# A change to a kernel

A Trainium2 kernel in Tile. Each change is traced through the code before it is run; then its result is given, and at the end why.

## The reference

~~~python
import numpy as np
import jax
import jax.numpy as jnp
def _softmax(x, axis=-1):
    return jax.nn.softmax(x, axis=axis)
def _gelu(x):
    return jax.nn.gelu(x, approximate=True)
def _silu(x):
    return jax.nn.silu(x)
def _sigmoid(x):
    return jax.nn.sigmoid(x)
def _layernorm(x, axis=-1, eps=1e-05):
    m = jnp.mean(x, axis=axis, keepdims=True)
    v = jnp.var(x, axis=axis, keepdims=True)
    return (x - m) / jnp.sqrt(v + eps)
def _scatter_add(tgt, idx, src, axis=0):
    return tgt.at[idx].add(src)
def _segment_sum(src, seg, n):
    return jax.ops.segment_sum(src, seg, n)
kernel_name = 'mk_gnn_ffn_d1_gnn_r8_dfbb2b'
def setup_inputs(seed: int=0):
    np.random.seed(seed)
    _w = jnp.asarray
    def _rec_inputs():
        import jax
        import jax.numpy as jnp
        _gk = jax.random.key(seed)
        x = -0.0003713 + 1 * jax.random.normal(jax.random.fold_in(_gk, 1), (6250, 256), jnp.float32)
        src = jax.random.randint(jax.random.fold_in(_gk, 2), (100000,), 0, 6250, jnp.int32)
        dst = jnp.minimum((6250 * jax.random.uniform(jax.random.fold_in(_gk, 3), (100000,)) ** 2.0).astype(jnp.int32), 49999)
        _o = jnp.argsort(dst, stable=True)
        src = src[_o]
        dst = dst[_o]
        return (x, src, dst)
    x, src, dst = _rec_inputs()
    def _L0_gnn_setup():
        import jax, jax.numpy as jnp
        import numpy as np
        N, IN_CH, HEADS, OUT_CH, E = (6250, 256, 4, 64, 100000)
        key = jax.random.key(seed)
        k1, k2, k3, k4, k5 = jax.random.split(key, 5)
        x = jax.random.normal(k1, (N, IN_CH), dtype=jnp.float32)
        edge_index = jax.random.randint(k2, (2, E), 0, N, dtype=jnp.int64)
        bw = float(np.sqrt(6.0 / (IN_CH + HEADS * OUT_CH)))
        ba = float(np.sqrt(6.0 / (HEADS + OUT_CH)))
        weight = jax.random.uniform(k3, (IN_CH, HEADS * OUT_CH), jnp.float32, -bw, bw)
        attn_l = jax.random.uniform(k4, (HEADS, OUT_CH), jnp.float32, -ba, ba)
        attn_r = jax.random.uniform(k5, (HEADS, OUT_CH), jnp.float32, -ba, ba)
        return {'x': x, 'edge_index': edge_index, 'weight': weight, 'attn_l': attn_l, 'attn_r': attn_r}
    _L0_gnn_all = _L0_gnn_setup()
    _L0_gnn_in = {k: v for k, v in _L0_gnn_all.items() if k in ('weight', 'attn_l', 'attn_r')}
    del _L0_gnn_all
    def _L0_ffn_setup():
        import jax, jax.numpy as jnp
        import numpy as np
        NUM_EXPERTS = 8
        TOP_K = 2
        B, S, D = (8, 1024, 256)
        def _moe(tokens, router_w, w1, b1, w2, b2):
            N = tokens.shape[0]
            E = router_w.shape[0]
            logits = tokens.astype(jnp.float32) @ router_w.astype(jnp.float32).T
            probs = jax.nn.softmax(logits, axis=-1)
            rw, re = jax.lax.top_k(probs, TOP_K)
            if TOP_K > 1:
                rw = rw / jnp.maximum(rw.sum(-1, keepdims=True), 1e-12)
            rw = rw.astype(tokens.dtype)
            combine = jnp.zeros((N, E), tokens.dtype).at[jnp.arange(N)[:, None], re].set(rw)
            out = tokens
            for e in range(E):
                h = jax.nn.gelu(tokens @ w1[e] + b1[e], approximate=False)
                y = h @ w2[e] + b2[e]
                out = out + combine[:, e:e + 1] * y
            return out
        key = jax.random.key(seed)
        ks = jax.random.split(key, 4)
        scale = 1.0 / np.sqrt(D).astype(np.float32)
        return {'input_embeddings': jax.random.normal(ks[0], (B, S, D), jnp.float32), 'router_w': jax.random.normal(ks[1], (NUM_EXPERTS, D), jnp.float32) * scale, 'w1': jax.random.normal(ks[2], (NUM_EXPERTS, D, D), jnp.float32) * scale, 'b1': jnp.zeros((NUM_EXPERTS, D), jnp.float32), 'w2': jax.random.normal(ks[3], (NUM_EXPERTS, D, D), jnp.float32) * scale, 'b2': jnp.zeros((NUM_EXPERTS, D), jnp.float32)}
    _L0_ffn_all = _L0_ffn_setup()
    _L0_ffn_in = {k: v for k, v in _L0_ffn_all.items() if k in ('router_w', 'w1', 'b1', 'w2', 'b2')}
    del _L0_ffn_all
    return {'x': x, 'src': src, 'dst': dst, 'L0_gnn_weight': _L0_gnn_in['weight'], 'L0_gnn_attn_l': _L0_gnn_in['attn_l'], 'L0_gnn_attn_r': _L0_gnn_in['attn_r'], 'L0_ffn_router_w': _L0_ffn_in['router_w'], 'L0_ffn_w1': _L0_ffn_in['w1'], 'L0_ffn_b1': _L0_ffn_in['b1'], 'L0_ffn_w2': _L0_ffn_in['w2'], 'L0_ffn_b2': _L0_ffn_in['b2']}
def reference(x, src, dst, L0_gnn_weight, L0_gnn_attn_l, L0_gnn_attn_r, L0_ffn_router_w, L0_ffn_w1, L0_ffn_b1, L0_ffn_w2, L0_ffn_b2):
    import jax
    import jax.numpy as jnp
    def _L0_gnn_ref(x, edge_index, weight, attn_l, attn_r):
        import jax, jax.numpy as jnp
        import numpy as np
        N, IN_CH, HEADS, OUT_CH, E = (6250, 256, 4, 64, 100000)
        heads, out_ch = attn_l.shape
        n = x.shape[0]
        xt = jnp.matmul(x, weight).reshape(-1, heads, out_ch)
        row, col = (edge_index[0], edge_index[1])
        alpha_l = jnp.einsum('ehd,hd->eh', xt[row], attn_l)
        alpha_r = jnp.einsum('ehd,hd->eh', xt[col], attn_r)
        alpha = jax.nn.softmax(jax.nn.leaky_relu(alpha_l + alpha_r, 0.01), axis=1)
        tmp = jnp.einsum('nh,nhd->nd', alpha[:n], xt[col[:n]])
        out = jnp.broadcast_to(tmp[:, None, :], (n, heads, out_ch))
        return out.reshape(n, heads * out_ch)
    def _L0_ffn_ref(input_embeddings, router_w, w1, b1, w2, b2):
        import jax, jax.numpy as jnp
        import numpy as np
        NUM_EXPERTS = 8
        TOP_K = 2
        B, S, D = (8, 1024, 256)
        def _moe(tokens, router_w, w1, b1, w2, b2):
            N = tokens.shape[0]
            E = router_w.shape[0]
            logits = tokens.astype(jnp.float32) @ router_w.astype(jnp.float32).T
            probs = jax.nn.softmax(logits, axis=-1)
            rw, re = jax.lax.top_k(probs, TOP_K)
            if TOP_K > 1:
                rw = rw / jnp.maximum(rw.sum(-1, keepdims=True), 1e-12)
            rw = rw.astype(tokens.dtype)
            combine = jnp.zeros((N, E), tokens.dtype).at[jnp.arange(N)[:, None], re].set(rw)
            out = tokens
            for e in range(E):
                h = jax.nn.gelu(tokens @ w1[e] + b1[e], approximate=False)
                y = h @ w2[e] + b2[e]
                out = out + combine[:, e:e + 1] * y
            return out
        b, s, d = input_embeddings.shape
        tokens = input_embeddings.reshape(b * s, d)
        return _moe(tokens, router_w, w1, b1, w2, b2).reshape(b, s, d)
    edge_index = jnp.stack([src, dst])
    x = x + _L0_gnn_ref(_layernorm(x, axis=-1), edge_index, L0_gnn_weight, L0_gnn_attn_l, L0_gnn_attn_r)
    x = x + _L0_ffn_ref(_layernorm(x, axis=-1)[None], L0_ffn_router_w, L0_ffn_w1, L0_ffn_b1, L0_ffn_w2, L0_ffn_b2)[0]
    return x
_drawn_inputs = setup_inputs
def setup_inputs(seed=0):
    import zlib
    import numpy as np
    out = dict(_drawn_inputs(seed))
    spreads = {'L0_ffn_b1': (0.0, 0.353), 'L0_ffn_b2': (0.0, 0.1)}
    factors = {}
    for name, (base, spread) in spreads.items():
        noise = np.random.default_rng([zlib.crc32(name.encode()), seed]).standard_normal(out[name].shape)
        drawn = base * np.exp(spread * noise) if base else spread * noise
        out[name] = jnp.asarray(drawn.astype(out[name].dtype))
    for name, factor in factors.items():
        out[name] = (out[name] * factor).astype(out[name].dtype)
    return out
~~~

## The kernel

This version passes the check below. Parts that the changes do not touch are left out, as marked.

~~~python
from contextlib import ExitStack
import concourse.bass as bass
import concourse.tile as tile
from concourse import mybir
from concourse.masks import make_identity
from concourse._compat import with_exitstack
from concourse.ap import dram_disjoint_views
FP = mybir.dt.float32
BF = mybir.dt.bfloat16
I32 = mybir.dt.int32
AF = mybir.ActivationFunctionType
ALU = mybir.AluOpType
AX = mybir.AxisListType
PSUM = bass.MemoryType.PSUM
DRAM = bass.MemoryType.DRAM
EPS = 1e-5
@with_exitstack
def kernel_body(
    ctx: ExitStack,
    tc: tile.TileContext,
    x: bass.AP,
    src: bass.AP,
    dst: bass.AP,
    weight: bass.AP,
    attn_l: bass.AP,
    attn_r: bass.AP,
    router_w: bass.AP,
    w1: bass.AP,
    b1: bass.AP,
    w2: bass.AP,
    b2: bass.AP,
    out: bass.AP,
):
    nc = tc.nc
    N, D = x.shape
    H, OC = attn_l.shape
    NE, _, F = w1.shape
    P = 128
    NT = -(-N // P)
    LAST = N - (NT - 1) * P
    GROUPS = [(0, 10), (10, 10), (20, 9), (29, 10), (39, 10)]
    NG = len(GROUPS)
    GT = max(n for _, n in GROUPS)
    DC = D // 128
    FC = F // 128
    HD = H * OC
    PATH = []
    for a in range(NE - 1):
        later = list(range(a + 1, NE))
        first = PATH[-1][1] if PATH and PATH[-1][1] > a else later[0]
        later.remove(first)
        PATH += [(a, b) for b in [first, *later]]
# ... lines 53 to 59 stand in the diff
    MEAN = AR + H
    C = MEAN + 1
    U = D
    ONE = U + OC
    TWO = ONE + NE
    LOG = TWO + NE
# ... lines 66 to 73 stand in the diff
    ps = ctx.enter_context(tc.tile_pool(name="ps", bufs=2, space=PSUM))
    dram = ctx.enter_context(tc.tile_pool(name="dram", bufs=1, space=DRAM))
    ctx.enter_context(tc.manual_schedule())
    def wide(v, n):
        return v.rearrange("p (t k) -> p t k", k=1).to_broadcast([v.shape[0], v.shape[1], n])
    def long(v, n):
# ... lines 80 to 85 stand in the diff
    b2_all = big[:, FC * NE * D : (FC + 1) * NE * D]
    b1_cols = const.tile([128, NE, FC], FP, name="b1_cols")
    count_up = const.tile([128, 128], FP, name="count_up")
    number = const.tile([128, 1], FP, name="number")
# ... lines 90 to 95 stand in the diff
    QUARTER = 32
    own = held.tile([128, DC, QUARTER], FP, name="own")
    al_sb = held.tile([P, 3, H, NT], BF, name="al_sb")
    own_r = held.tile([P, NT, NE], FP, name="own_r")
    huge_b = held.tile([128, 128], BF, name="huge_b")
    ones_b = held.tile([128, 128], BF, name="ones_b")
    before_b = held.tile([P, P], BF, name="before_b")
    order = held.tile([P, NE], FP, name="order")
    pairs = held.tile([P, NPAIR], FP, name="pairs")
    member = held.tile([NS, NE, NPAIR], FP, name="member")
    minus_half = held.tile([P, GT], FP, name="minus_half")
    half_c = const.tile([P, 2], FP, name="half_c")
    eps_c = held.tile([P, 1], FP, name="eps_c")
# ... lines 109 to 118 stand in the diff
    assert NT <= BIG + NOWN + min(NOWN, GROUPS[0][1])
    xd_own = held.tile([P, NOWN * D], FP, name="xd_own")
    def xd(t):
        k, of = (t - NOWN, big) if NOWN <= t < NOWN + BIG else (t % (NOWN + BIG), xd_own)
        return of[:, k * D : (k + 1) * D]
    def x_of(t):
        g = max(k for k in range(NG) if GROUPS[k][0] <= t)
        return xs[g][:, t - GROUPS[g][0], :D]
    work = early.enter_context(tc.tile_pool(name="work", bufs=2))
    small = early.enter_context(tc.tile_pool(name="small", bufs=2))
    def tiny(name, n, bufs=2):
        return small.tile([P, n], FP, name=name, bufs=bufs, tag=name)
    setup = ctx.enter_context(ExitStack())
    first_pool = setup.enter_context(tc.tile_pool(name="setup", bufs=1))
    raw = first_pool.tile([128, DC, HD], FP, name="raw")
    rows = first_pool.tile([NE, D], FP, name="rows")
    att = first_pool.tile([2 * H, OC], FP, name="att")
    edges = [first_pool.tile([NT, P], I32, name=name) for name in ("dst_rows", "src_rows")]
    whole = (NT - 1) * P
    for of in edges:
        nc.vector.memset(of, 0)
    g_last, n_last = GROUPS[-1]
    nc.vector.memset(xs[-1][96:, n_last - 1, :D], 0.0)
    x_v = x[0:whole, :].rearrange("(t p) d -> p t d", p=P)
    for of, e in zip(edges, (dst, src)):
        nc.sync.dma_start(of[: NT - 1, :], e[0:whole].rearrange("(t p) -> t p", p=P))
        nc.sync.dma_start(of[NT - 1 :, :LAST], e[whole:N].rearrange("(t p) -> t p", t=1))
        if e is dst:
            nc.sync.dma_start(xs[0][:, :4, :D], x_v[:, :4, :])
    nc.scalar.dma_start(raw, weight.rearrange("(c p) f -> p c f", p=128))
    nc.scalar.dma_start(rows, router_w)
    for k, a in enumerate((attn_r, attn_l)):
        nc.scalar.dma_start(att[k * H : (k + 1) * H, :], a)
    for g, (t0, n) in enumerate(GROUPS):
        for k in range(0, n, 4):
            m = min(4, NT - 1 - t0 - k, n - k)
            if m > 0 and t0 + k > 0:
                nc.sync.dma_start(xs[g][:, k : k + m, :D], x_v[:, t0 + k : t0 + k + m, :])
    for p0, p1 in ((0, 96), (96, LAST)):
        nc.sync.dma_start(xs[-1][p0:p1, n_last - 1, :D], x[whole + p0 : whole + p1, :])
    for of, pattern, k in ((count_up, [[1, 128]], 0), (number, [[0, 1]], 1)):
        nc.gpsimd.iota(
            of, pattern=pattern, base=0, channel_multiplier=k,
# ... lines 162 to 183 left out
    def turn(of, t0, n):
        blocks = []
        for c in range(DC):
            pt = ps.tile([128, n * P], FP, name="pt", tag="t")
# ... lines 188 to 195 left out
    PARTS = [(0, 12), (12, 12), (24, 12), (36, 13)]
    OWN = [
# ... lines 198 to 250 left out
    for c in range(DC):
        for k in range(H // 2):
            pt = ps.tile([128, 128], FP, name="pt", tag="t")
# ... lines 254 to 267 left out
    for k, (op, by) in enumerate(
        ((ALU.bitwise_and, P - 1), (ALU.logical_shift_right, P.bit_length() - 1))
    ):
        part = edges[0] if k else first_pool.tile([NT, P], I32, name="src_part")
# ... lines 272 to 313 left out
        for k, to in enumerate((member, other)):
# ... lines 315 to 330 left out
    def source_statistics(q):
        t0, n = PARTS[q]
# ... lines 333 to 345 left out
    def back(k):
        q, t0, n = OWN[k]
# ... lines 348 to 354 left out
    def source_end(q):
        t0, n = PARTS[q]
# ... lines 357 to 360 left out
        pa, at = pas.pop(q), slice(t0, t0 + n)
# ... lines 362 to 370 left out
    def root(to, of):
        nc.gpsimd.tensor_scalar(of, of, EPS, None, ALU.add)
        nc.gpsimd.tensor_tensor(to, of, minus_half[:, : of.shape[1]], ALU.pow)
    pxss, sqs, rstd_ds = {}, {}, {}
    def features(g, i, blocks, k):
# ... lines 376 to 382 left out
            pxss[g] = work.tile([P, GROUPS[g][1], C], FP, name="pxs")
            sqs[g] = tiny("sq", GROUPS[g][1], 3)
        pxs = pxss[g]
        nc.scalar.copy(pxs[:, i, :], px)
        junk = work.tile([P, D], FP, name="junk", bufs=1)
        nc.scalar.activation(
            junk, xd(GROUPS[g][0] + i), AF.Square, bias=pxs[:, i, MEAN:], scale=ROOT_D,
            accum_out=sqs[g][:, i : i + 1],
# ... lines 391 to 395 left out
    def look_up(g, i, n):
        if i == 0:
            ags[g] = small.tile([P, GROUPS[g][1], H], FP, name="ag", tag="ag")
        pl = ps.tile([P, n, H, NT], FP, name="pl", tag="m")
        for k in range(n):
            t = GROUPS[g][0] + i + k
            for part in range(3):
                nc.tensor.matmul(
                    pl[:, k, :, :], high_1[:, t * P : (t + 1) * P],
                    al_sb[:, part, :, :], start=(part == 0), stop=False,
                )
            nc.tensor.matmul(
                pl[:, k, :, :], huge_b,
                low_0[:, t : t + 1, :].to_broadcast([P, H, NT]), start=False, stop=True,
            )
        return lambda: nc.vector.tensor_reduce(ags[g][:, i : i + n, :], pl, AX.X, ALU.max)
    exs = {}
    def attend_1(g):
        n = GROUPS[g][1]
        z = small.tile([P, n, H], FP, name="z")
        nc.vector.tensor_tensor(
            z, pxss[g][:, :, AR : AR + H], wide(rstd_ds[g], H), ALU.mult
        )
        nc.vector.tensor_tensor(z, z, ags.pop(g), ALU.add)
        lr = small.tile([P, n, H], FP, name="lr")
        nc.vector.scalar_tensor_tensor(lr, z, 0.01, z, op0=ALU.mult, op1=ALU.max)
        m = tiny("m", n)
        nc.vector.tensor_reduce(m, lr, AX.X, ALU.max)
        nc.vector.tensor_tensor(lr, lr, wide(m, H), ALU.subtract)
        exs[g] = lr
    def exponents(g):
        lr, n = exs[g], GROUPS[g][1]
        ex = small.tile([P, n, H], FP, name="ex")
        nc.scalar.activation(ex, lr, AF.Exp)
        exs[g] = ex
    def attend_2(g):
        ex, n = exs.pop(g), GROUPS[g][1]
        s = tiny("s", n)
        nc.vector.tensor_reduce(s, ex, AX.X, ALU.add)
        nc.vector.reciprocal(s, s)
        nc.vector.tensor_tensor(s, s, rstd_ds.pop(g), ALU.mult)
        alpha = small.tile([P, n, H], FP, name="alpha")
        nc.vector.tensor_tensor(alpha, ex, wide(s, H), ALU.mult)
        exs[g] = alpha
    def attend_3(g, i, n):
        at = slice(i, i + n)
        v = pxss[g][:, at, :AR].rearrange("p t (h k) -> p t h k", k=HB)
        nc.vector.tensor_tensor(
            v, v,
            exs[g][:, at, :].rearrange("p t (h k) -> p t h k", k=1)
            .to_broadcast([P, n, H, HB]), ALU.mult,
        )
        nc.vector.tensor_tensor(v[:, :, 0:2, :], v[:, :, 0:2, :], v[:, :, 2:4, :], ALU.add)
# ... lines 449 to 455 stand in the diff
        row, at, n = xs[g], group(g), GROUPS[g][1]
        def first_of(v, name, one):
            e = small.tile([P, n, NE], FP, name="eq")
            nc.vector.scalar_tensor_tensor(
                e, v, 0.0, long(order, n), op0=ALU.is_ge, op1=ALU.mult
            )
            f = tiny(f"{name}f", n)
            nc.vector.tensor_reduce(f, e, AX.X, ALU.max)
            nc.vector.tensor_tensor(one, long(order, n), wide(f, NE), ALU.is_equal)
            return f
        logits = small.tile([P, n, NE], FP, name="logits")
        one1 = row[:, :, ONE : ONE + NE]
        nc.vector.tensor_tensor(logits, own_r[:, at, :], one1, ALU.add)
        m1 = tiny("m1", n)
        nc.vector.tensor_reduce(m1, logits, AX.X, ALU.max)
        nc.vector.tensor_tensor(logits, logits, wide(m1, NE), ALU.subtract)
        yield
        f1 = first_of(logits, "a", one1)
        yield
        rest = small.tile([P, n, NE], FP, name="rest")
        nc.vector.scalar_tensor_tensor(
            rest, one1, -3e38, logits, op0=ALU.mult, op1=ALU.add
        )
        nc.vector.tensor_reduce(row[:, :, LOG], rest, AX.X, ALU.max)
        nc.vector.tensor_tensor(
            rest, rest, row[:, :, LOG:].to_broadcast([P, n, NE]), ALU.subtract
# ... lines 482 to 500 stand in the diff
            pk[:, 1:, :], ones_b, mine[:, 0:1, :].to_broadcast([P, n, NPAIR]),
            start=True, stop=False,
        )
        nc.tensor.matmul(pk[:, 1:n, :], before_b, mine[:, 1:, :], start=False, stop=False)
        for i in range(1, n):
            nc.tensor.matmul(
                pk[:, i + 1 :, :], ones_b, mine[:, i : i + 1, :].to_broadcast([P, n - i, NPAIR]),
                start=False, stop=(i == n - 1),
# ... lines 509 to 524 stand in the diff
    pace = held.tile([P, 1], FP, name="pace")
    def paced(t, n, of):
        nc.gpsimd.tensor_copy(pace[: of.shape[0]], of)
        for i in range(t, min(t + n, NT)):
            gather(i)
    fillers = {
        1: weights_columns,
        2: pair_tables,
        7: lambda: nc.vector.tensor_tensor(
            low_0[:, :NT, :], long(count_up[:, :NT], NT), wide(low, NT), ALU.not_equal
        ),
        8: lambda: nc.vector.tensor_scalar(
            high_1[:, : NT * P], high_1[:, : NT * P], number, None, ALU.is_equal
        ),
    }
    FEATURES = [
        (g, b, min(4, n - b)) for g, (_, n) in enumerate(GROUPS) for b in range(0, n, 4)
    ]
    def turn_features(k):
        g, b, n = FEATURES[k]
        return turn(xd, GROUPS[g][0] + b, n)
    source_statistics(0)
    for k, (q, t0, n) in enumerate(OWN):
        after = turn(x_of, *OWN[k + 1][1:]) if k + 1 < len(OWN) else turn_features(0)
# ... lines 549 to 564 left out
    def load_experts():
        for c in range(FC):
            nc.sync.dma_start(
                b1_cols[:, :, c : c + 1],
                b1[:, c * 128 : (c + 1) * 128].rearrange("e (p o) -> p e o", o=1),
            )
        for c in range(FC):
            nc.sync.dma_start(
                we2[:, c, :].rearrange("p (e f) -> p e f", f=D),
                w2[:, c * 128 : (c + 1) * 128, :].rearrange("e p f -> p e f"),
            )
    def load_biases():
        nc.sync.dma_start(
            b2_all, bass.AP(tensor=b2.tensor, offset=b2.offset, ap=[[0, 128], [1, NE * D]])
        )
# ... lines 580 to 595 stand in the diff
            pending.pop(0)()
    def tasks(g):
        n = GROUPS[g][1]
        at = {i: [] for i in range(n)}
        def put(i, what):
            at[min(i, n - 1)].append(what)
        if g >= 1:
            f = g - 1
            m = GROUPS[f][1]
            put(1, lambda: attend_1(f))
            put(2, lambda: exponents(f))
            put(2, lambda: attend_2(f))
            for i in range(0, m, 3):
                put(3 + i // 3, lambda i=i: attend_3(f, i, min(3, m - i)))
            steps = route(f)
            for i in range(5):
                put(7 + i // 2, lambda: next(steps))
        if g >= 2:
            f2 = g - 2
            put(1, lambda: rank(f2))
# ... lines 616 to 623 stand in the diff
        if b == 0:
            at = tasks(g)
        after = None
        for j in range(n):
            i = b + j
            features(g, i, blocks, j)
            t = GROUPS[g][0] + i
            if t % 2 == 0 and t + AHEAD < NT:
                paced(t + AHEAD, 2, pxss[g][:, i, :1])
            if j == 0 and k + 1 < len(FEATURES):
# ... lines 634 to 636 left out
                pending.append(look_up(g, i - 1, 2))
            elif i == GROUPS[g][1] - 1:
                pending.append(look_up(g, i, 1))
            if i == GROUPS[g][1] - 1:
                feature_root(g)
                if g == 2:
                    counting()
            for what in at[i]:
                what()
        blocks = after
# ... lines 647 to 655 stand in the diff
    steps = route(z)
    for _ in steps:
        pass
    rank(z)
    ranked(z)
    def keep_on(n):
# ... lines 662 to 669 stand in the diff
    starts = held.tile([P, NPAIR], FP, name="starts")
# ... lines 671 to 703 stand in the diff
                to[:, :, at], steps_b[:, :k, :n], long(of[:, at], k), ALU.is_equal
            )
        nc.vector.tensor_scalar(
            by[:, 0, :, at], of_slice[:, :, at], number, None, ALU.mult
        )
# ... lines 709 to 717 stand in the diff
        nc.vector.tensor_scalar(
            edge[:, k : k + 1], number[:NS], float(TS), float(k * TS), ALU.mult, ALU.add
        )
    has = small.tile([NS, NPAIR], FP, name="has", bufs=1)
    nc.vector.tensor_scalar(has, ends[:NS], edge[:, 0:1], None, ALU.is_gt)
    nc.vector.scalar_tensor_tensor(
        has, starts[:NS], edge[:, 1:2], has, op0=ALU.is_lt, op1=ALU.mult
    )
    nc.vector.scalar_tensor_tensor(
        has, count[:NS], 0.0, has, op0=ALU.is_gt, op1=ALU.mult
    )
    nc.vector.tensor_tensor(member, member, long(has, NE), ALU.mult)
    takes = small.tile([NS, NE], FP, name="takes", bufs=1)
    nc.vector.tensor_reduce(takes, member, AX.X, ALU.max)
    upto = small.tile([NS, NE], FP, name="upto", bufs=1)
    nc.vector.tensor_tensor_scan(upto, takes, takes, zero[:NS], op0=ALU.add, op1=ALU.bypass)
    every = small.tile([NS, 1], BF, name="every", bufs=1)
    nc.vector.tensor_copy(every, upto[:, NE - 1 :])
    pu = ps.tile([NS, 1], FP, name="pu", tag="r")
    nc.tensor.matmul(pu, before_b[:NS, :NS], every, start=True, stop=True)
    fields = small.tile([NS, 2, NE], BF, name="fields", bufs=1)
    nc.vector.tensor_scalar(
        fields[:, 0, :], number[:NS].to_broadcast([NS, NE]), -float(NS - 1), None, ALU.add
    )
    nc.vector.tensor_scalar(fields[:, 1, :], count_up[:NS, :NE], -float(NE), None, ALU.add)
    unit = small.tile([NS, NE], FP, name="unit", bufs=1)
    nc.vector.tensor_scalar(unit, upto, pu, float(2 * NU - 1), ALU.add, ALU.add)
    nc.vector.scalar_tensor_tensor(
        unit, takes, -2.0 * NU, unit, op0=ALU.mult, op1=ALU.add
    )
    is_unit = work.tile([NS, NE, NU], BF, name="is_unit", tag="tT", bufs=4)
    nc.vector.tensor_tensor(
        is_unit, long(count_up[:NS, :NU], NE), wide(unit, NU), ALU.is_equal
    )
    tile_of = small.tile([TS, NS], FP, name="tile_of", bufs=1)
    nc.vector.tensor_copy(tile_of, pi[:, 1, :])
    nc.vector.scalar_tensor_tensor(
        held_by, tile_of, float(P), pi[:, 0, :], op0=ALU.mult, op1=ALU.add
    )
    xrs, toks, norms, w1s, hids = ({} for _ in range(5))
    TOGETHER = [(0, 1)] + [(s, min(2, NS - s)) for s in range(1, NS, 2)]
    def fetch(k):
        s0, n = TOGETHER[k]
        xr = const.tile([TS, 2, R], FP, name="xr", bufs=XR)
        for i in range(n):
            nc.gpsimd.indirect_dma_start(
                out=xr[:, i, :], out_offset=None, in_=table[:, :],
                in_offset=bass.IndirectOffsetOnAxis(
                    ap=held_by[:, s0 + i : s0 + i + 1], axis=0
                ),
            )
        xrs[k] = xr
    XR = 4
    for k in range(3):
        fetch(k)
    pf = ps.tile([1, 2, NU], FP, name="pf2", tag="r")
    for k in range(2):
        for e in range(NE):
            nc.tensor.matmul(
# ... lines 777 to 783 stand in the diff
    nc.vector.tensor_scalar(which[:, 2, :], which[:, 1, :], float(NE - 1), None, ALU.min)
    for_act = const.tile([1, NU], I32, name="for_act")
    nc.vector.tensor_copy(for_act, which[:, 2, :])
    for_pe = const.tile([1, NU, 2], I32, name="for_pe")
    for_dve = const.tile([1, NU, 3], I32, name="for_dve")
    for k, of in ((0, 0), (1, 2)):
        nc.vector.tensor_scalar(for_pe[:, :, k], which[:, of, :], float(D), None, ALU.mult)
    nc.vector.tensor_copy(for_dve[:, :, 0:2], for_pe)
    nc.vector.scalar_tensor_tensor(
# ... lines 793 to 805 stand in the diff
    at_act, at_pe, at_dve, at_sp = {}, {}, {}, {}
    def last(s):
        return min(2 * s + 1 + NPAIR - 1, NU - 1)
    def low_slice(u):
        return min(s for s in range(NS) if last(s) >= u)
    def norm(k):
        s0, n = TOGETHER[k]
        xr = xrs[k]
        xv = xr[:, :n, :D].rearrange("p s (h d) -> p s h d", d=OC)
        nc.vector.tensor_tensor(
            xv, xv,
            xr[:, :n, U : U + OC].rearrange("p s (h d) -> p s h d", h=1)
            .to_broadcast([TS, n, H, OC]),
            ALU.add,
        )
        yield
        stats = late.tile([TS, 2, 6], FP, name="stats2")
        mv = late.tile([TS, 2, 2], FP, name="mv2")
        for i in range(n):
            nc.vector.bn_stats(stats[:, i, :], xr[:, i, :D])
        for i in range(n):
            nc.vector.bn_aggr(mv[:, i, :], stats[:, i, :])
        nm = late.tile([TS, 5, 2], FP, name="nm")
        scale, bias, more, second, log = (nm[:, i, :n] for i in range(5))
        nc.gpsimd.tensor_scalar(mv[:, :n, 1], mv[:, :n, 1], EPS, None, ALU.add)
        nc.gpsimd.tensor_tensor(scale, mv[:, :n, 1], half_c[:, :n], ALU.pow)
        yield
        nc.vector.tensor_tensor(log, scale, xr[:, :n, LOG], ALU.mult)
        nc.vector.scalar_tensor_tensor(
            bias, mv[:, :n, 0], -1.0, scale, op0=ALU.mult, op1=ALU.mult
        )
        nc.vector.tensor_scalar(more, scale, 1.0, None, ALU.add)
        tok = late.tile([TS, 2, D], FP, name="tok")
        for i in range(2):
            if i < n:
                nc.scalar.activation(
                    tok[:, i, :], xr[:, i, :D], AF.Identity, bias=bias[:, i : i + 1],
                    scale=scale[:, i : i + 1],
# ... lines 844 to 846 left out
        nc.scalar.activation(second, log, AF.Tanh, scale=0.5)
        for i in range(2):
            if i < n:
                s = s0 + i
                nc.scalar.activation(
                    acc[:, s * D : (s + 1) * D], xr[:, i, :D], AF.Identity,
                    bias=bias[:, i : i + 1], scale=more[:, i : i + 1],
# ... lines 854 to 856 left out
        nc.vector.tensor_tensor(
            xr[:, :n, TWO : TWO + NE], xr[:, :n, TWO : TWO + NE],
# ... lines 859 to 861 left out
        for i in range(n):
            to = (s0 + i) * (NE + 1)
# ... lines 864 to 868 left out
    def turn_slice(s):
        tok = toks.pop(s)
        pt = ps.tile([128, DC, TS], FP, name="pt2", tag="t")
# ... lines 872 to 876 left out
    def name_units(u):
        n = min(LOADS, NU - u)
        why = "sums of at most one entry each"
        for engine, of, to, k in (
            (ENGINES.SP, for_act[0:1, u : u + n], at_sp, 4),
            (ENGINES.Activation, for_act[0:1, u : u + n], at_act, 1),
            (ENGINES.PE, for_pe[0:1, u : u + n, :].rearrange("o u k -> o (u k)"), at_pe, 2),
            (ENGINES.DVE, for_dve[0:1, u : u + n, :].rearrange("o u k -> o (u k)"), at_dve, 3),
        ):
            _, vals = nc.values_load_multi_w_load_instructions(
                of, engines=[engine], min_val=0, max_val=NS * D,
                skip_runtime_bounds_check_because=why,
            )
            if k == 4:
                for i in range(n):
                    to[u + i] = nc.s_assert_within(vals[i], 0, NE - 1, skip_runtime_bounds_check_because=why)
                continue
            for i in range(n):
                a, b = low_slice(u + i), min((u + i) // 2, NS - 1)
                bounds = {
                    1: [(0, NE - 1)],
                    2: [(a * D, b * D), (0, (NE - 1) * D)],
                    3: [
                        (a * D, b * D), (0, (NE - 1) * D),
# ... lines 901 to 903 left out
                to[u + i] = [
# ... lines 905 to 909 left out
    def fill(u):
        w = late.tile([128, DC * F], FP, name="w", bufs=6)
        nc.sync.dma_start(
            w.rearrange("p (c f) -> p c f", f=F),
            w1_v[bass.ds(at_sp[u], 1), :, :, :].rearrange("o p c f -> (o p) c f"),
        )
        w1s[u] = w
    def first(u):
        w = w1s.pop(u)
        ph = ps.tile([128, FC, TS], FP, name="ph", tag="m")
        rows_at = at_pe[u][0]
        for j in range(FC):
            for c in range(DC):
                nc.tensor.matmul(
                    ph[:, j, :], w[:, c * F + j * 128 : c * F + (j + 1) * 128],
                    tokT[:, bass.ds(rows_at + c * TS, TS)],
                    start=(c == 0), stop=(c == DC - 1),
                )
        hid = late.tile([128, FC, TS], FP, name="hid", bufs=LAG + 2)
        for j in range(FC):
            nc.scalar.activation(
                hid[:, j, :], ph[:, j, :], AF.Gelu, bias=b1_cols[:, :, j][:, bass.ds(at_act[u][0], 1)]
            )
        hids[u] = hid
    def second(u):
        hid = hids.pop(u)
        py = ps.tile([TS, D], FP, name="py", tag="px")
        for j in range(FC):
            nc.tensor.matmul(
                py, hid[:, j, :], we2[:, j, bass.ds(at_pe[u][1], D)],
                start=(j == 0), stop=(j == FC - 1),
            )
        to = acc[:, bass.ds(at_dve[u][0], D)]
        share = shares[:, bass.ds(at_dve[u][2], 1)]
# ... lines 944 to 953 stand in the diff
    name_units(0)
    for u in range(4):
        fill(u)
    norms = [norm(k) for k in range(2)]
    def go_on(k, n):
        for _ in range(n):
            next(norms[k], None)
    go_on(0, 3)
    go_on(1, 2)
    turn_slice(0)
# ... lines 964 to 1010 left out
    for i, (shape, dtype) in enumerate(_OUTS):
# ... lines 1012 to 1018 left out
~~~

## The check

Each version is built for the chip and then run in the instruction-level simulator with its race detector on. The run must end, and the outputs must be finite and agree with the reference within bounds. A version can fail by a data race, a semaphore race, a deadlock, NaN or inf, wrong values, a read of memory that it has not written, or a refusal by the build. The simulator fills memory that was never written with NaN and refuses most reads of bytes that still belong to an earlier tile. Tile gives a tile its slot at its first write; tiles of one tag take their slots in the order in which the code first writes them, while other ready work may be reordered; a deadlock over slots is found when the kernel is built. The race detector takes semaphore waits and drains, with what follows from them, as order. Queue order serves between TensorE's matmuls and transposes, except in the row-tile case below; on another engine it does not order a compute instruction's write after an earlier compute instruction's read, whatever the distance. It also counts as data races, when nothing orders them, two engines on one PSUM bank and 32-partition quadrant, reads included; two matmuls from different row tiles of one tiling mode into one bank and quadrant; and two Pool instructions in which different Q7 cores both read or both write the same 16 partitions, the cores being counted from each operand's start partition. A wait on an engine's compute instruction covers its earlier compute instructions. Most reads of SBUF or PSUM bytes last written under another tensor's name are refused, padding included.

## Change 1, to the kernel above

~~~diff
--- before.py
+++ after.py
@@ -53,7 +53,9 @@
     assert all(set(p) & set(q) for p, q in zip(PATH, PATH[1:]))
     NPAIR = len(PATH)
     TS = 128
-    NS = -(-N // TS)
+    ND = 2
+    NTS = NT - ND
+    NS = -(-(N - ND * P) // TS)
     NU = 2 * NS + NPAIR - 1
     HB = OC + NE
     AR = H * HB
@@ -66,8 +68,9 @@
     R = LOG + 1
     HUGE = 2.0**127
     ROOT_D = D**-0.5
-    assert sum(n for _, n in GROUPS) == NT == NS and HD == D and F == D and NE == 8
+    assert sum(n for _, n in GROUPS) == NT and NTS == NS and NTS % 2 == 1 and HD == D and F == D and NE == 8
     assert 96 <= LAST < P
+    out_parts = dram_disjoint_views(out, NS + 1)
     const = ctx.enter_context(tc.tile_pool(name="const", bufs=1))
     early = ctx.enter_context(ExitStack())
     held = early.enter_context(tc.tile_pool(name="held", bufs=1))
@@ -80,6 +83,8 @@
         return v.rearrange("p (t k) -> p t k", t=1).to_broadcast([v.shape[0], n, v.shape[1]])
     def group(g):
         return slice(GROUPS[g][0], sum(GROUPS[g]))
+    def sorted_of(g):
+        return slice(max(GROUPS[g][0] - ND, 0), sum(GROUPS[g]) - ND)
     BIG = 31
     big = const.tile([128, BIG * D], FP, name="big")
     we2 = big[:, : FC * NE * D].rearrange("p (c k) -> p c k", c=FC)
@@ -90,6 +95,7 @@
     ident = const.tile([128, 128], FP, name="ident")
     ident_b = const.tile([128, 128], BF, name="ident_b")
     held_by = const.tile([TS, NS], I32, name="held_by")
+    held_out = const.tile([TS, NS], I32, name="held_out")
     dst_sb = held.tile([P, NT], I32, name="dst_sb")
     xs = [held.tile([P, n, R], FP, name=f"x{g}") for g, (_, n) in enumerate(GROUPS)]
     w_sb = held.tile([128, DC, C], FP, name="w_sb")
@@ -109,10 +115,11 @@
     zero = held.tile([P, 1], FP, name="zero")
     valid = held.tile([P, 1], FP, name="valid")
     counts = held.tile([P, NG + 1, NPAIR], FP, name="counts")
-    mine_all = held.tile([P, NT, NPAIR], BF, name="mine_all")
-    rank_all = held.tile([P, NT], FP, name="rank_all")
+    mine_all = held.tile([P, NTS, NPAIR], BF, name="mine_all")
+    rank_all = held.tile([P, NTS], FP, name="rank_all")
     outside = held.tile([P, 1], FP, name="outside")
     NTE = NT + NT % 2
+    NTO = NTS + NTS % 2
     high_1 = held.tile([P, NTE * P], BF, name="high_1")
     low_0 = held.tile([P, NTE, NT], BF, name="low_0")
     NOWN = 9
@@ -449,7 +456,7 @@
         nc.vector.tensor_tensor(
             xs[g][:, at, U : U + HB], v[:, :, 0, :], v[:, :, 1, :], ALU.add
         )
-    table = dram.tile([NT * P, R], FP, name="table")
+    table = dram.tile([NTS * P, R], FP, name="table")
     table_v = table.rearrange("(t p) r -> p t r", p=P)
     ranks = {}
     def route(g):
@@ -482,19 +489,23 @@
         )
         yield
         f2 = first_of(rest, "b", row[:, :, TWO : TWO + NE])
-        nc.sync.dma_start(table_v[:, at, :], row)
+        k = ND if g == 0 else 0
+        nc.sync.dma_start(table_v[:, sorted_of(g), :], row[:, k:, :])
         yield
         pair = tiny("pair", n)
         nc.vector.tensor_tensor(pair, f1, f2, ALU.add)
-        mine = mine_all[:, at, :]
-        nc.vector.tensor_tensor(mine, long(pairs, n), wide(pair, NPAIR), ALU.is_equal)
+        mine = mine_all[:, sorted_of(g), :]
+        nc.vector.tensor_tensor(
+            mine, long(pairs, n - k), wide(pair[:, k:], NPAIR), ALU.is_equal
+        )
         if g == NG - 1:
             nc.vector.tensor_scalar(
                 mine[:, n - 1, :], mine[:, n - 1, :], valid, None, ALU.mult
             )
         yield
     def rank(g):
-        n, mine = GROUPS[g][1], mine_all[:, group(g), :]
+        mine = mine_all[:, sorted_of(g), :]
+        n = mine.shape[1]
         pk = ps.tile([P, n + 1, NPAIR], FP, name="rank", tag="r")
         nc.tensor.matmul(pk[:, 0, :], before_b, mine[:, 0, :], start=True, stop=True)
         nc.tensor.matmul(
@@ -509,16 +520,17 @@
             )
         ranks[g] = pk
     def ranked(g):
-        n, pk = GROUPS[g][1], ranks.pop(g)
+        pk = ranks.pop(g)
+        n = pk.shape[1] - 1
         nc.vector.tensor_tensor(
             counts[:, g + 1, :], counts[:, g, :], pk[:, n, :], ALU.add
         )
         mr = small.tile([P, n, NPAIR], FP, name="mr", tag="mr", bufs=1)
-        nc.vector.tensor_tensor(mr, pk[:, :n, :], mine_all[:, group(g), :], ALU.mult)
-        nc.vector.tensor_reduce(rank_all[:, group(g)], mr, AX.X, ALU.add)
+        nc.vector.tensor_tensor(mr, pk[:, :n, :], mine_all[:, sorted_of(g), :], ALU.mult)
+        nc.vector.tensor_reduce(rank_all[:, sorted_of(g)], mr, AX.X, ALU.add)
         if g == NG - 1:
             nc.vector.tensor_tensor(
-                rank_all[:, NT - 1 :], rank_all[:, NT - 1 :], outside, ALU.add
+                rank_all[:, NTS - 1 :], rank_all[:, NTS - 1 :], outside, ALU.add
             )
     AHEAD = 20
     OWN_FROM = len(OWN) - AHEAD // 2
@@ -580,16 +592,146 @@
     mid = early.enter_context(tc.tile_pool(name="mid", bufs=2))
     CUT = 26
     steps_b = mid.tile([P, TS, CUT], BF, name="steps_b", bufs=1)
-    count_b = mid.tile([P, NTE], BF, name="count_b", bufs=1)
+    count_b = mid.tile([P, NTO], BF, name="count_b", bufs=1)
     def counting():
         nc.gpsimd.iota(
             steps_b, pattern=[[1, TS], [0, CUT]], base=0, channel_multiplier=0,
             allow_small_or_imprecise_dtypes=True,
         )
         nc.gpsimd.iota(
-            count_b, pattern=[[1, NTE]], base=0, channel_multiplier=0,
+            count_b, pattern=[[1, NTO]], base=0, channel_multiplier=0,
             allow_small_or_imprecise_dtypes=True,
         )
+    UNSORTED = [(d, e) for d in range(ND) for e in range(NE)]
+    spare = [big[:, k * D : (k + 1) * D] for k in range((FC + 1) * NE, BIG)]
+    d_acc, d_tok, d_y = spare[:ND], spare[ND : 2 * ND], spare[2 * ND :][:3]
+    d_nm = mid.tile([P, 8, ND], FP, name="d_nm", bufs=1)
+    d_sum, d_mean, d_var, d_scale, d_bias, d_more, d_log, d_second = (
+        d_nm[:, i, :] for i in range(8)
+    )
+    d_share = mid.tile([P, ND, NE], FP, name="d_share", bufs=1)
+    d_row = xs[0]
+    w1_parts = {}
+    d_of = {}
+    def load_unsorted(k):
+        e0, e1 = ((0, 6), (6, NE))[k]
+        of = held.tile([128, (12, 11)[k] * D], FP, name=f"unsorted{k}", tag=f"x{k + 1}")
+        for e in range(e0, e1):
+            w1_parts[e] = of[:, (e - e0) * DC * F : (e - e0 + 1) * DC * F]
+            nc.sync.dma_start(
+                w1_parts[e].rearrange("p (c f) -> p c f", f=F),
+                w1[e : e + 1, :, :].rearrange("o (c p) f -> p (o c) f", p=128),
+            )
+        if k:
+            at = 2 * DC * F
+            d_of["tokT"] = of[:, at : at + ND * D]
+            at += ND * D
+            d_of["hid"] = [of[:, at + i * D : at + (i + 1) * D] for i in range(3)]
+            at += 3 * D
+            d_of["b2"] = of[:NE, at : at + D]
+            d_of["shareT"] = of[:NE, at + D : at + D + ND * P]
+            nc.sync.dma_start(d_of["b2"], b2)
+    def complete():
+        for d in range(ND):
+            v = d_row[:, d, :D].rearrange("p (h k) -> p h k", k=OC)
+            nc.gpsimd.tensor_tensor(
+                v, v, d_row[:, d : d + 1, U : U + OC].to_broadcast([P, H, OC]), ALU.add
+            )
+    def sums():
+        for d in range(ND):
+            nc.scalar.activation(
+                d_y[0], d_row[:, d, :D], AF.Identity, accum_out=d_sum[:, d : d + 1]
+            )
+        nc.gpsimd.tensor_scalar(d_mean, d_sum, -ROOT_D / D, None, ALU.mult)
+    def squares():
+        for d in range(ND):
+            nc.scalar.activation(
+                d_y[0], d_row[:, d, :D], AF.Square, bias=d_mean[:, d : d + 1],
+                scale=ROOT_D, accum_out=d_var[:, d : d + 1],
+            )
+        root(d_scale, d_var)
+        nc.gpsimd.tensor_scalar(d_mean, d_mean, 1.0 / ROOT_D, None, ALU.mult)
+        nc.gpsimd.tensor_tensor(d_bias, d_mean, d_scale, ALU.mult)
+        nc.gpsimd.tensor_scalar(d_more, d_scale, 1.0, None, ALU.add)
+        nc.gpsimd.tensor_tensor(d_log, d_scale, d_row[:, :ND, LOG], ALU.mult)
+        nc.gpsimd.tensor_tensor(
+            d_row[:, :ND, TWO : TWO + NE], d_row[:, :ND, TWO : TWO + NE],
+            d_row[:, :ND, ONE : ONE + NE], ALU.subtract,
+        )
+    def scaled():
+        for to, by in ((d_tok, d_scale), (d_acc, d_more)):
+            for d in range(ND):
+                nc.scalar.activation(
+                    to[d], d_row[:, d, :D], AF.Identity, bias=d_bias[:, d : d + 1],
+                    scale=by[:, d : d + 1],
+                )
+    def turn_unsorted():
+        for d in range(ND):
+            pt = ps.tile([128, DC, P], FP, name="pt4", tag="t")
+            for c in range(DC):
+                nc.tensor.transpose(pt[:, c, :], d_tok[d][:, c * 128 : (c + 1) * 128], ident)
+            nc.scalar.copy(
+                d_of["tokT"][:, d * D : (d + 1) * D].rearrange("p (c t) -> p c t", t=P), pt
+            )
+    def unsorted_shares():
+        nc.scalar.activation(d_second, d_log, AF.Tanh, scale=0.5)
+        nc.gpsimd.tensor_scalar(d_second, d_second, 0.5, 0.5, ALU.mult, ALU.add)
+        for d in range(ND):
+            nc.gpsimd.tensor_scalar(
+                d_share[:, d, :], d_row[:, d, TWO : TWO + NE], d_second[:, d : d + 1], None,
+                ALU.mult,
+            )
+        nc.gpsimd.tensor_tensor(d_share, d_share, d_row[:, :ND, ONE : ONE + NE], ALU.add)
+    def unsorted_first(k):
+        d, e = UNSORTED[k]
+        w, tokT = w1_parts[e], d_of["tokT"]
+        ph = ps.tile([128, FC, P], FP, name="ph4", tag="m")
+        for j in range(FC):
+            for c in range(DC):
+                nc.tensor.matmul(
+                    ph[:, j, :], w[:, c * F + j * 128 : c * F + (j + 1) * 128],
+                    tokT[:, (d * DC + c) * P : (d * DC + c + 1) * P],
+                    start=(c == 0), stop=(c == DC - 1),
+                )
+        hid = d_of["hid"][k % 3]
+        for j in range(FC):
+            nc.scalar.activation(
+                hid[:, j * P : (j + 1) * P], ph[:, j, :], AF.Gelu, bias=b1_cols[:, e, j : j + 1]
+            )
+    def add_to(d, k, py, scale):
+        y = d_y[k % 3]
+        nc.scalar.activation(y, py, AF.Identity, scale=scale)
+        nc.gpsimd.tensor_tensor(d_acc[d], d_acc[d], y, ALU.add)
+    def unsorted_second(k):
+        d, e = UNSORTED[k]
+        hid = d_of["hid"][k % 3]
+        py = ps.tile([P, D], FP, name="py4", tag="t")
+        for j in range(FC):
+            nc.tensor.matmul(
+                py, hid[:, j * P : (j + 1) * P], we2[:, j, e * D : (e + 1) * D],
+                start=(j == 0), stop=(j == FC - 1),
+            )
+        add_to(d, k, py, d_share[:, d, e : e + 1])
+    def unsorted_biases():
+        for d in range(ND):
+            pt = ps.tile([NE, P], FP, name="pt5", tag="t")
+            nc.tensor.transpose(pt, d_share[:, d, :], ident)
+            to = d_of["shareT"][:, d * P : (d + 1) * P]
+            nc.scalar.copy(to, pt)
+            py = ps.tile([P, D], FP, name="py5", tag="t")
+            nc.tensor.matmul(py, to, d_of["b2"], start=True, stop=True)
+            add_to(d, d, py, 1.0)
+    gone = [0]
+    def unsorted_units(n):
+        for k in range(gone[0], min(gone[0] + n, len(UNSORTED) + 1)):
+            if k < len(UNSORTED):
+                unsorted_first(k)
+            if k > 0:
+                unsorted_second(k - 1)
+        gone[0] += n
+        if gone[0] == len(UNSORTED) + 1:
+            for d in range(ND):
+                nc.sync.dma_start(out_parts[NS][d * P : (d + 1) * P, :], d_acc[d])
     pending = []
     def settle():
         while pending:
@@ -616,8 +758,12 @@
             put(2, lambda: ranked(f2))
         if g == 3:
             put(0, load_experts)
+            put(5, lambda: load_unsorted(0))
         if g == 4:
             put(0, load_biases)
+            put(1, lambda: load_unsorted(1))
+            for i, what in ((1, complete), (3, sums), (5, squares), (8, scaled)):
+                put(i, what)
         return at
     at = {}
     for k, (g, b, n) in enumerate(FEATURES):
@@ -647,9 +793,17 @@
     settle()
     z = NG - 1
     n = GROUPS[z][1]
+    turn_unsorted()
     attend_1(z)
     exponents(z)
+    warm = small.tile([P, 1], FP, name="warm", bufs=1)
+    nc.scalar.activation(warm, exs[z][:, 0, :1], AF.Gelu)
+    unsorted_shares()
+    unsorted_units(2)
     rank(z - 1)
+    unsorted_units(2)
+    unsorted_biases()
+    unsorted_units(3)
     ranked(z - 1)
     attend_2(z)
     attend_3(z, 0, n)
@@ -662,8 +816,7 @@
         pt = ps.tile([128, 4 * P], FP, name="pt3", tag="t")
         for _ in range(n):
             nc.tensor.matmul(pt, ident_b, long(ident_b, 4), start=True, stop=True)
-    warm = small.tile([P, 1], FP, name="warm", bufs=1)
-    nc.scalar.activation(warm, exs[z][:, 0, :1], AF.Gelu)
+    unsorted_units(4)
     count = counts[:, NG, :]
     ends = held.tile([P, NPAIR], FP, name="ends")
     nc.vector.tensor_tensor_scan(ends, count, count, zero, op0=ALU.add, op1=ALU.bypass)
@@ -671,33 +824,37 @@
     nc.vector.tensor_tensor(starts, ends, count, ALU.subtract)
     base = small.tile([P, NG, NPAIR], FP, name="base", bufs=1)
     nc.vector.tensor_tensor(base, counts[:, :NG, :], long(starts, NG), ALU.add)
-    ms = work.tile([P, NT, NPAIR], FP, name="ms", tag="pxs")
+    ms = work.tile([P, NTS, NPAIR], FP, name="ms", tag="pxs")
     for g in range(NG):
         nc.vector.tensor_tensor(
-            ms[:, group(g), :], mine_all[:, group(g), :],
-            base[:, g : g + 1, :].to_broadcast([P, GROUPS[g][1], NPAIR]), ALU.mult,
-        )
-    place = small.tile([P, NT], FP, name="place", bufs=1)
+            ms[:, sorted_of(g), :], mine_all[:, sorted_of(g), :],
+            base[:, g : g + 1, :].to_broadcast(
+                [P, sorted_of(g).stop - sorted_of(g).start, NPAIR]
+            ), ALU.mult,
+        )
+    place = small.tile([P, NTS], FP, name="place", bufs=1)
     nc.vector.tensor_reduce(place, ms, AX.X, ALU.add)
-    place_i = small.tile([P, NT], I32, name="place_i", bufs=1)
+    place_i = small.tile([P, NTS], I32, name="place_i", bufs=1)
     nc.vector.tensor_tensor(place_i, place, rank_all, ALU.add)
     parts = []
     for k, (op, by) in enumerate(
         ((ALU.logical_shift_right, TS.bit_length() - 1), (ALU.bitwise_and, TS - 1))
     ):
-        part_i = small.tile([P, NT], I32, name=f"part_i{k}", bufs=1)
+        part_i = small.tile([P, NTS], I32, name=f"part_i{k}", bufs=1)
         nc.vector.tensor_scalar(part_i, place_i, by, None, op)
-        part = small.tile([P, NTE], BF, name=f"part{k}", bufs=1)
-        if NTE > NT:
-            nc.vector.memset(part[:, NT:], -1.0)
-        nc.vector.tensor_copy(part[:, :NT], part_i)
+        part = small.tile([P, NTO], BF, name=f"part{k}", bufs=1)
+        if NTO > NTS:
+            nc.vector.memset(part[:, NTS:], -1.0)
+        nc.vector.tensor_copy(part[:, :NTS], part_i)
         parts.append(part)
     slice_b, lane_b = parts
     pi = ps.tile([TS, 2, NS], FP, name="pi", tag="px")
-    of_lane = held.tile([P, TS, NTE], BF, name="of_lane", tag="high_1")
-    of_slice = held.tile([P, NS, NTE], BF, name="of_slice", tag="low_0")
-    by = work.tile([P, 2, NS, NTE], BF, name="by", tag="pxs")
-    for t0, t1 in ((0, 10), (10, 24), (24, NTE)):
+    of_lane = held.tile([P, TS, NTO], BF, name="of_lane", tag="high_1")
+    of_slice = held.tile([P, NS, NTO], BF, name="of_slice", tag="low_0")
+    by = work.tile([P, 2, NS, NTO], BF, name="by", tag="pxs")
+    for t0, t1 in ((0, 10), (10, 24), (24, NTO)):
+        if t0 == 10:
+            unsorted_units(1)
         at, n = slice(t0, t1), t1 - t0
         for to, k, of in ((of_lane, TS, lane_b), (of_slice, NS, slice_b)):
             nc.vector.tensor_tensor(
@@ -709,9 +866,9 @@
         nc.vector.tensor_tensor(
             by[:, 1, :, at], of_slice[:, :, at], long(count_b[:, at], NS), ALU.mult
         )
-        for t in range(t0, min(t1, NT)):
+        for t in range(t0, min(t1, NTS)):
             nc.tensor.matmul(
-                pi, of_lane[:, :, t], by[:, :, :, t], start=(t == 0), stop=(t == NT - 1)
+                pi, of_lane[:, :, t], by[:, :, :, t], start=(t == 0), stop=(t == NTS - 1)
             )
     edge = small.tile([NS, 2], FP, name="edge", bufs=1)
     for k in range(2):
@@ -777,7 +934,8 @@
                 pf[:, k, :], fields[:, k, e : e + 1], is_unit[:, e, :],
                 start=(e == 0), stop=(e == NE - 1),
             )
-    keep_on(26)
+    unsorted_units(5)
+    keep_on(6)
     which = small.tile([1, 3, NU], FP, name="which", tag="mr", bufs=1)
     for k, n in enumerate((NS - 1, NE)):
         nc.vector.tensor_scalar(which[:, k, :], pf[:, k, :], float(n), None, ALU.add)
@@ -793,13 +951,14 @@
         for_dve[:, :, 2], which[:, 0, :], float(NE + 1), which[:, 1, :],
         op0=ALU.mult, op1=ALU.add,
     )
+    nc.vector.tensor_scalar(held_out, held_by, ND * P, None, ALU.add)
     early.close()
     late = ctx.enter_context(tc.tile_pool(name="late", bufs=3))
     tokT = late.tile([128, NS * D], FP, name="tokT", bufs=1)
     acc = late.tile([128, NS * D], FP, name="acc", bufs=1)
     shares = late.tile([128, NS * (NE + 1)], FP, name="shares", bufs=1)
     nc.vector.memset(shares, 0.0)
-    ends_at = dram_disjoint_views(out, NS)
+    ends_at = out_parts[:NS]
     LOADS = 8
     w1_v = w1.rearrange('e (c p) f -> e p c f', p=128)
     ENGINES = mybir.EngineType
@@ -944,10 +1103,10 @@
         for y in (b2_all[:, bass.ds(at_dve[u][1], D)], py):
             nc.vector.scalar_tensor_tensor(to, y, share, to, op0=ALU.mult, op1=ALU.add)
     def finish(s):
-        n = min(TS, N - s * TS)
+        n = min(TS, N - ND * P - s * TS)
         nc.gpsimd.indirect_dma_start(
             out=ends_at[s][:, :],
-            out_offset=bass.IndirectOffsetOnAxis(ap=held_by[:n, s : s + 1], axis=0),
+            out_offset=bass.IndirectOffsetOnAxis(ap=held_out[:n, s : s + 1], axis=0),
             in_=acc[:n, s * D : (s + 1) * D], in_offset=None,
         )
     LAG = 2
~~~

### Trace

**Step 1: the diff, hunk by hunk.**
- Constants: `ND = 2`, `NTS = NT - ND`, new `NS`, `assert`, `out_parts` of `NS + 1` views.
- `sorted_of(g)`; `held_out` in `const`; `mine_all`, `rank_all` shrink to `NTS`; `NTO` added.
- `table` has `NTS * P` rows; `route`, `rank`, `ranked` index by `sorted_of`.
- `count_b` is sized `NTO`. New unsorted path: `d_nm`, `d_share` in `mid`; `unsorted0/1` under tags `x1`, `x2` of `held`; slices 24..30 of `big`; PSUM tags `t` and `m`.
- Tasks at g=3 and g=4; calls of `unsorted_units` spread over the tail; `warm` moves up; `keep_on(26)` becomes 6.
- The placement block uses `NTS`/`NTO`; `held_out = held_by + 256`; `finish` scatters through `held_out`.

**Step 2: sizes.** N=6250, so NT=49 and LAST=106. NTS=47; 5994/128 rounds up to 47, so NS=47, which is odd, and the assert holds. NPAIR=28, NU=94+27=121. `TOGETHER` is (0,1) and 23 pairs, starting at 1..45.

**Step 3: `sorted_of`.** g=0 gives 0..8, g=1 8..18, g=2 18..27, g=3 27..37, g=4 37..47. These tile 0..47 without gaps. In `route(0)`, `row[:, 2:, :]` has 8 entries for 8 table tiles. `wide(pair[:, k:], NPAIR)` is [P,8,28], equal to `mine`. For g=4, k=0 and `mine[:, n - 1, :]` is index 9 of 10. `rank(0)` has n=8: `pk` is [P,9,28], and the last trip, i=7, writes `pk[:, 8:, :]` with one block and `stop`. `ranked` takes n from `pk.shape[1] - 1` = 8. Consistent.

**Step 4: do pad rows land somewhere harmful?** `outside` is filled in lines left out. If it puts them at 6250 and up, the slice number is 48 and `is_equal` against 0..46 never matches, so those lanes of `held_by` sum to 0 and gather row 0. If it is NS-based (`NS * TS` or more), the slice number is 47 or more and never matches either. Either way `finish(46)` has n = 5994-5888 = 106 and drops them. The forms considered are harmless; the line itself is not shown.

**Step 5: placement loop.** NTO=48; `memset(part[:, NTS:], -1.0)` fills column 47. Trips are 0..10, 10..24 and 24..48; the widest is 24, within CUT=26. `start` at t=0, `stop` at t=46. `of_lane` is 128*48=6144 elements in a slot of 6400; `of_slice` is 47*48 in 50*49; `by` is 9024 bytes in the `pxs` slot of 10*293*4=11720. `unsorted_units(1)` falls inside the `pi` accumulation, but `pi` holds tag `px` and the unit uses `m` and `t`. As the Trainium skill's PSUM page has it, `first_mm` clears bits only in its own bank, so `pi` keeps its partial sum.

**Step 6: are `x1` and `x2` free when reused?** R=337. `x1` is 13480 bytes and `unsorted0` 12288; `x2` is 12132 and `unsorted1` 11264. Five `xs` tiles coexist with `bufs=1`, so each name is its own tag. The last user of `x1` is `route(1)`, stepped in tasks(2) at i=7..8; `load_unsorted(0)` comes at g=3, i=5. `route(2)` ends at g=3, i=9; `load_unsorted(1)` is g=4, i=1. The release precedes the new first write in program order, so no cycle over slots.

**Step 7: inside `unsorted1`.** Floats 0..1024 hold experts 6 and 7, `tokT` 1024..1536, `hid` 1536..2304, `b2` 2304..2560, `shareT` 2560..2816. The total is 11*256=2816. Every part is written under this name before its read: the DMAs of `w1`, `turn_unsorted`, the Gelu activations, the DMA of `b2`, and the copy to `shareT`. All closed.

**Step 8: slices 24..30 of `big`.** `xd(t)` uses slice t-9 for t in 9..39, so these were tiles 33..39. Group 3 ends at 38, and tile 39 is i=0 of group 4. `sums` first writes `d_y[0]` (slice 28, tile 37) at g=4, i=3; `scaled` writes at i=8. `we2` and `b2_all` cover slices 0..23 only. No overlap with a live tile.

**Step 9: is `xs[0]` still whole?** Nothing takes tag `x0`. `route(0)` wrote ONE, TWO and LOG during g=1, and its DMA sends only rows 2 onward. `complete` adds U per head over [P,4,64], as `norm` does.

**Step 10: arithmetic.** `d_mean = -sum*ROOT_D/D`; Square of `ROOT_D*x + d_mean` sums to the variance. `root` gives (var+eps)^-0.5 with `minus_half[:, :2]`. `d_mean/ROOT_D` is -mean, so `d_bias` = -mean*scale. `d_acc` = x*(scale+1)+bias, which is x plus its layernorm. The share is ONE + sigmoid(log)*(TWO-ONE), since 0.5*tanh(0.5*log)+0.5 is the sigmoid. It agrees with top-2 renormalised weights.

**Step 11: units.** Calls are 2+2+3+4+1+5 = 17 = 16+1. k=0 runs `unsorted_first(0)`; k=1 runs first(1) and second(0); k=9 runs first(9), with d=1, e=1, and second(8); k=16 runs second(15), then the output DMA. `hid` rotates over 3 buffers and is read one step later. Biases are added once per d after four steps. Weight slices `c*F + j*128` match the `(c f)` load, and `tokT` column `(d*DC+c)*P` matches the copy's `(c t)`.

**Step 12: engines and PSUM.** `pt4`, `py4`, `py5`, `ph4` each take at most 1 KiB of one bank. Only `nc.scalar` reads them; the Pool adds use SBUF `y`, so no Pool operand is in PSUM. Pool operands start at partition 0, so cores keep their own partitions. In `ph4`, j=1's `start` clears bits after j=0's sum is complete, and data stays. K=8 in `py5` starts at partition 0 for both operands. Pool with a pointer scalar, `d_second[:, d : d + 1]`, is a new form; the Trainium skill states no ban.

**Step 13: `warm` earlier.** `exs[z]` is `ex` after `exponents(z)`, so `[:, 0, :1]` is written. `attend_2` pops it afterwards.

**Step 14: output.** `held_out` is integer-valued below 2^24, so the add is exact; it is written before `early.close()` from `held_by`, in `const`. Sorted tokens go to rows 256..6249, each once; `out_parts[47]` takes rows 0..255. Views and bytes are both disjoint.

**Step 15: space.** `d_nm`, `d_share` and `held_out` add about 320 bytes, while `mine_all` and others shrink by over 120. `late` loses 4 KiB. Growth is tiny; the total cannot be formed from the printed lines.

**Step 16: forecast.** No fault was found. The riskiest new access is the reuse of `x1`/`x2` by `load_unsorted`, closed by `put(5, lambda: load_unsorted(0))` and `put(1, lambda: load_unsorted(1))` falling after the last `next(steps)` of routes 1 and 2. Residual doubt sits in the unseen `outside` and the Pool scalar operand. The version is expected to pass.

Verdict before the run: it passes the check (chance of passing: 86 in 100).

### Result

The version passed the check. It also gave the right result on a Trainium2 chip.

## Why change 1 passed

A near version produced NaN or inf:

~~~text
NonfiniteError: table_252 has 7414 nan elements, 17.1875% of the runs that the gather moves
~~~

From that version to this one:

~~~diff
--- before.py
+++ after.py
@@ -96,4 +96,5 @@
     ident_b = const.tile([128, 128], BF, name="ident_b")
     held_by = const.tile([TS, NS], I32, name="held_by")
+    held_out = const.tile([TS, NS], I32, name="held_out")
     dst_sb = held.tile([P, NT], I32, name="dst_sb")
     xs = [held.tile([P, n, R], FP, name=f"x{g}") for g, (_, n) in enumerate(GROUPS)]
@@ -456,5 +457,5 @@
             xs[g][:, at, U : U + HB], v[:, :, 0, :], v[:, :, 1, :], ALU.add
         )
-    table = dram.tile([NT * P, R], FP, name="table")
+    table = dram.tile([NTS * P, R], FP, name="table")
     table_v = table.rearrange("(t p) r -> p t r", p=P)
     ranks = {}
@@ -490,5 +491,5 @@
         f2 = first_of(rest, "b", row[:, :, TWO : TWO + NE])
         k = ND if g == 0 else 0
-        nc.sync.dma_start(table_v[:, at.start + k : at.stop, :], row[:, k:, :])
+        nc.sync.dma_start(table_v[:, sorted_of(g), :], row[:, k:, :])
         yield
         pair = tiny("pair", n)
@@ -599,5 +600,5 @@
         )
         nc.gpsimd.iota(
-            count_b, pattern=[[1, NTO]], base=ND, channel_multiplier=0,
+            count_b, pattern=[[1, NTO]], base=0, channel_multiplier=0,
             allow_small_or_imprecise_dtypes=True,
         )
@@ -642,13 +643,13 @@
                 d_y[0], d_row[:, d, :D], AF.Identity, accum_out=d_sum[:, d : d + 1]
             )
-        nc.gpsimd.tensor_scalar(d_mean, d_sum, -1.0 / (ROOT_D * ROOT_D * ROOT_D), None, ALU.mult)
+        nc.gpsimd.tensor_scalar(d_mean, d_sum, -ROOT_D / D, None, ALU.mult)
     def squares():
         for d in range(ND):
             nc.scalar.activation(
                 d_y[0], d_row[:, d, :D], AF.Square, bias=d_mean[:, d : d + 1],
-                scale=1.0 / ROOT_D, accum_out=d_var[:, d : d + 1],
+                scale=ROOT_D, accum_out=d_var[:, d : d + 1],
             )
         root(d_scale, d_var)
-        nc.gpsimd.tensor_scalar(d_mean, d_mean, ROOT_D, None, ALU.mult)
+        nc.gpsimd.tensor_scalar(d_mean, d_mean, 1.0 / ROOT_D, None, ALU.mult)
         nc.gpsimd.tensor_tensor(d_bias, d_mean, d_scale, ALU.mult)
         nc.gpsimd.tensor_scalar(d_more, d_scale, 1.0, None, ALU.add)
@@ -951,4 +952,5 @@
         op0=ALU.mult, op1=ALU.add,
     )
+    nc.vector.tensor_scalar(held_out, held_by, ND * P, None, ALU.add)
     early.close()
     late = ctx.enter_context(tc.tile_pool(name="late", bufs=3))
@@ -1105,5 +1107,5 @@
         nc.gpsimd.indirect_dma_start(
             out=ends_at[s][:, :],
-            out_offset=bass.IndirectOffsetOnAxis(ap=held_by[:n, s : s + 1], axis=0),
+            out_offset=bass.IndirectOffsetOnAxis(ap=held_out[:n, s : s + 1], axis=0),
             in_=acc[:n, s * D : (s + 1) * D], in_offset=None,
         )
~~~

The easiest place to break is the gather of slice 46. 5994 sorted tokens fill 47 slices of 128, so lanes 106 to 127 hold none. By the sums that build `held_by`, an empty lane gets 0, and `fetch` gathers all 128 lanes, so row 0 of `table` is read although `finish` drops it later.

Here row 0 is written: `table` has `NTS * P` rows, and `table_v[:, sorted_of(g), :]` fills tiles 0 to 46 across the five groups. `count_b` starts at 0, and the shift to output rows sits apart, in `held_out`.

The near version kept `NT * P` rows, wrote from `at.start + k`, which skips tiles 0 and 1, and put the shift in `base=ND`. Real tokens then pointed correctly at tile 2 onward, but an empty lane still held 0, a row nobody wrote. The message fits exactly: 22 of 128 rows is 17.1875%, and 22 rows of 337 floats are 7414. The deciding rule comes from the check and the message: never-written memory is NaN, and the gather may not move it.

The trace in hindsight. The forecast was right. Step 3 decided it: `sorted_of` covers 0 to 47 without gaps, so every `table` row is written. Step 4 found the risky lanes ("gather row 0") but closed them by `finish` dropping them. The near version's `finish` stops at the same n and its run still failed, at the gather; the trace never joined step 4 to step 3's coverage. Step 4 rested on the left-out line that fills `outside`, and step 12 left open the Pool scalar operand; the pass settles both for the simulator, and the chip run gave the right result.

To carry over. When a change stops some tiles from being written to a gathered table, work out which row the lanes without a token fetch (here index 0) and check that this row is written, even if the result is discarded later.
